# A change to a kernel

A Trainium2 kernel in raw Bass. Each change is traced through the code before it is run; then its result is given, and at the end why.

## The inputs

From the reference program:

~~~python
kernel_name = 'mk_gnn_preln_d1_gnn_r16_673c24'
~~~

The reference program's inputs, by name, type and shape:

~~~text
x: float32 [1024, 512]
src: int32 [16384]
dst: int32 [16384]
L0_gnn_cond: float32 [16, 256, 512]
L0_gnn_bn_w: float32 [512]
L0_gnn_bn_b: float32 [512]
L0_gnn_gcn_in_w: float32 [512, 512]
L0_gnn_gcn_in_b: float32 [512]
L0_gnn_gcn_out_w: float32 [512, 512]
L0_gnn_gcn_out_b: float32 [512]
L0_gnn_Wq: float32 [4, 512, 512]
L0_gnn_Wk: float32 [4, 512, 512]
L0_gnn_Wv: float32 [4, 512, 512]
L0_gnn_Wo: float32 [4, 512, 512]
L0_gnn_ln2_w: float32 [4, 512]
L0_gnn_ln2_b: float32 [4, 512]
L0_gnn_ln3_w: float32 [4, 512]
L0_gnn_ln3_b: float32 [4, 512]
L0_gnn_geglu_w: float32 [4, 512, 4096]
L0_gnn_geglu_b: float32 [4, 4096]
L0_gnn_ffo_w: float32 [4, 2048, 512]
L0_gnn_ffo_b: float32 [4, 512]
~~~

## The kernel

This version passes the check below. Parts that the changes do not touch are left out, as marked.

~~~python
import concourse.bass as bass
from concourse import mybir
from contextlib import ExitStack
def gnn_preln_kernel(
    nc: bass.Bass,
    x: bass.AP,
    src: bass.AP,
    dst: bass.AP,
    condT: bass.AP,
    pieces: bass.AP,
    cols: bass.AP,
    rows: bass.AP,
    out: bass.AP,
):
# ... lines 15 to 22 left out
    P = 128
    N, D = x.shape
    NT, KC = N // P, D // P
# ... lines 26 to 28 left out
    E = src.shape[0] * src.shape[1]
    CHUNKS = E // P
    HALF = N // 2
# ... lines 32 to 36 left out
    COL = {"bn_w": 0, "bn_b": 4, "ln2_w": 8, "ln2_b": 24, "ln3_w": 40, "ln3_b": 56, "geglu_b": 72}
    EPS = 1e-5
    FLUSHES = 3
    FLUSH = (CHUNKS + NT - 1) // FLUSHES
    SLOTS = CHUNKS + NT
    RING = 8
    DIGIT, MID_LOW, MID_HIGH = 5776.0, 2880.0, 2880.0
    SHIFT, MINUS = 545.0, -238.5
    ROUND = 1.5 * 2.0 ** 23
    Q_SCALE = 0.125
    assert NT == GROUPS and L * 32 == 128 and FLUSH * FLUSHES == CHUNKS + NT - 1 and CHUNKS == P
    assert P * SHIFT * MINUS == -(MID_LOW + DIGIT * MID_HIGH) and FLUSH * P + 1 <= 2 * MID_LOW + 1
    assert (FLUSH * P + 1) * DIGIT - DIGIT * MID_HIGH - MID_LOW < 2.0 ** 24 and MID_LOW + DIGIT * MID_HIGH < 2.0 ** 24
    with ExitStack() as ctx:
        def sb(name, shape, dt, where=ctx):
            return where.enter_context(nc.sbuf_tensor(name, shape, dt))
        def sem(name):
            return ctx.enter_context(nc.semaphore(name))
        stage = sb("stage", [P, 2, 1024], f32)
        oT_hi = sb("oT_hi", [P, PAIRS, P], f32r)
        oT_lo = sb("oT_lo", [P, PAIRS, P], f32r)
        o_full = sb("o_full", [P, PAIRS, P], f32)
        full = sb("full", [P, 2, D], f32)
        bias_row = sb("bias_row", [P, D], f32)
        cols_sb = sb("cols_sb", [P, cols.shape[1]], f32)
        ident = sb("ident", [P, P], f32)
        mhalf = sb("mhalf", [P, NT], f32)
        stats = sb("stats", [P, 2, 6], f32)
        mv = sb("mv", [P, 2], f32)
        veps = sb("veps", [P, 1], f32)
        rstd = sb("rstd", [P, 1], f32)
        nmx = sb("nmx", [P, 2], f32)
        rsum = sb("rsum", [P, 2], f32)
        rinv = sb("rinv", [P, 2], f32)
        deg = sb("deg", [P, NT], f32)
        dinv = sb("dinv", [P, NT], f32)
        bn = sb("bn", [P, 8], f32)
        x_stats = sb("x_stats", [P, NT, 6], f32)
        x_mv = sb("x_mv", [P, NT, 2], f32)
        x_veps = sb("x_veps", [P, NT], f32)
        x_rstd = sb("x_rstd", [P, NT], f32)
        index = sb("index", [P, 1], f32)
        need = sb("need", [P, 1], f32)
        x_nm = sb("x_nm", [P, NT], f32)
        first_c = sb("first_c", [P, 1], f32)
        start_c = sb("start_c", [P, NT], f32)
        def overlay(*uses):
            made = []
            for use in uses:
                with ExitStack() as where:
                    made.append([sb(*one, where) for one in use])
            big = max(sum(size(one) for one in use) for use in uses)
            ctx.enter_context(nc.sbuf_tensor(f"room_of_{uses[0][0][0]}", [P, big], mybir.dt.int8))
            return made
        def size(one):
            n = 2 if one[2] in (f16, i16) else 4
            for d in one[1][1:]:
                n *= d
            return n
        (h,), (oh_s, oh_d, iota0, iota1, shift, minus, before, ones16, ind, ge, per_col, need_row), (_, raw0) = overlay(
            [("h", [P, NT, D], f32)],
            [("oh_s", [P, RING, P], f16), ("oh_d", [P, RING, HALF], f16), ("iota0", [P, SLOTS + 1], f16),
             ("iota1", [P, HALF], f16), ("shift", [P, HALF], f16), ("minus", [P, P], f16),
             ("before", [P, P], f16), ("ones16", [P, P], f16), ("ind", [P, NT, P], f16),
             ("ge", [P, SLOTS], f16), ("per_col", [P, NT], f16), ("need_row", [P, P], f16)],
            [("over_h", [P, 2, 1024], f32), ("raw0", [P, 2, 1024], f32)])
        (w_hi,), (_, dig_h, xs_a) = overlay(
            [("w_hi", [P, 4, KC, D], f32r)],
            [("over_wq_hi", [P, KC, D], f32), ("dig_h", [P, NT, HALF], f32), ("xs_a", [P, NT // 2, D], f32)])
        (w_lo,), (_, dig_l, xs_b) = overlay(
            [("w_lo", [P, 4, KC, D], f32r)],
            [("over_wq_lo", [P, KC, D], f32), ("dig_l", [P, NT, HALF], f32), ("xs_b", [P, NT // 2, D], f32)])
        (at_hi,), cond, xT3 = overlay(
            [("at_hi", [P, NT, N], f32r)],
            [(f"cond{s}_{part}", [P, KC, 2 * M], f32r) for s in range(2) for part in ("hi", "lo")],
            [(f"xT3{s}_{part}", [P, KC, HALF], f32r) for s in range(2) for part in ("hi", "lo")])
        cond_hi, cond_lo, xT3_hi, xT3_lo = cond[0::2], cond[1::2], xT3[0::2], xT3[1::2]
        (at_lo,), (counts,), (z1, x1), (v_hi, v_lo), (wg_hi, wg_lo) = overlay(
            [("at_lo", [P, NT, N], f32r)],
            [("counts", [P, NT, N], f32)],
            [("z1", [P, NT, D], f32), ("x1", [P, NT, D], f32)],
            [("v_hi", [P, 2, 4, D], f32r), ("v_lo", [P, 2, 4, D], f32r)],
            [("wg_hi", [P, 2, KC, 2, 256], f32r), ("wg_lo", [P, 2, KC, 2, 256], f32r)])
        (x0T,), (oh_s2, oh_d2), (at16,), (xs_2,), (kT_hi, kT_lo, pT), (wf_hi, wf_lo) = overlay(
            [("x0T", [P, KC, N], f32)],
            [("oh_s2", [P, RING, P], f16), ("oh_d2", [P, RING, HALF], f16)],
            [("at16", [P, NT, N], i16)],
            [("xs_2", [P, NT, D], f32)],
            [("kT_hi", [P, 2 * M], f32r), ("kT_lo", [P, 2 * M], f32r),
             ("pT", [P, 4, 2, P], f32r)],
            [("wf_hi", [P, 2, 2, D], f32r), ("wf_lo", [P, 2, 2, D], f32r)])
        (d_low, d_high), (xs_hi,), (at16b,), (pe_, pn, q_sb, z2, xT2_hi, xT2_lo), (f0_hi, f0_lo) = overlay(
            [("d_low", [P, CHUNKS, 32], f16), ("d_high", [P, CHUNKS, 32], f16)],
            [("xs_hi", [P, NT, D], f32r)],
            [("at16b", [P, NT, N], i16)],
            [("p_exp", [P, 2, M], f32), ("p_norm", [P, 2, M], f32), ("q_sb", [P, D], f32),
             ("z2", [P, D], f32), ("xT2_hi", [P, KC, P], f32r), ("xT2_lo", [P, KC, P], f32r)],
            [("f0_hi", [P, 2, N], f32r), ("f0_lo", [P, 2, N], f32r)])
        (xs_lo,), (z3,), (f1_hi, f1_lo) = overlay(
            [("xs_lo", [P, NT, D], f32r)],
            [("z3", [P, NT, D], f32)],
            [("f1_hi", [P, 2, N], f32r), ("f1_lo", [P, 2, N], f32r)])
        (ends_i, low_i, pay, d5, pos, chunk, lane, nchunk, srt, bank_i), (qbd_hi, qbd_lo), (gel, ff) = overlay(
            [("ends_i", [P, 2, CHUNKS], i32), ("low_i", [P, CHUNKS], i32), ("pay", [P, 2, CHUNKS], f32),
             ("d5", [P, 2, CHUNKS], f16), ("pos", [P, CHUNKS], f32), ("chunk", [P, CHUNKS], f32),
             ("lane", [P, CHUNKS], f32), ("nchunk", [P, CHUNKS], f32), ("srt", [P, 4, SLOTS], f32), ("bank_i", [P, SLOTS], i32)],
            [("qbd_hi", [P, PAIRS, 2, P], f32r), ("qbd_lo", [P, PAIRS, 2, P], f32r)],
            [("gel", [P, 2, D], f32), ("ff", [P, 2, D], f32)])
        yT_hi = w_hi[:, 1:3].rearrange("p a c n -> p (a c n)").rearrange("p (k n) -> p k n", n=N)
        yT_lo = w_lo[:, 1:3].rearrange("p a c n -> p (a c n)").rearrange("p (k n) -> p k n", n=N)
        f_hi, f_lo = [f0_hi, f1_hi], [f0_lo, f1_lo]
        pos_in = dig_h[:, 0:2, :].rearrange("p a (c n) -> p (a c) n", n=P)
        strip = ind[:, :, :].rearrange("p b n -> p (b n)")[:, 0:HALF + 3 * P]
        one_of = [ind[:, 3, :], ind[:, 7, :]]
# ... lines 151 to 156 stand in the diff
        sums = ps[:, :, :].rearrange("p a n -> p (a n)")
        K_BANK, V_BANK, S_BANK, T_BANK, PV_BANK, X_BANK, Y_BANK = 0, 1, 2, 3, 4, 6, 7
        at_s = nc.dram_tensor("at_s", [P, NT * N], i16, kind="Internal").ap()
        res_s = nc.dram_tensor("res_s", [N, D], f32, kind="Internal").ap()
        x_in = [sem("x_in0"), sem("x_in1")]
        cols_in, ends_in, row_in = sem("cols_in"), sem("ends_in"), sem("row_in")
        stage_in = [sem("stage_in0"), sem("stage_in1")]
        raw_in = sem("raw_in")
        res_out = [sem("res_out0"), sem("res_out1")]
        res_in = [sem("res_in0"), sem("res_in1")]
        at_out, at_in, out_done = sem("at_out"), sem("at_in"), sem("out_done")
        waited = sem("waited")
        const_ok, iota_ok, before_ok = sem("const_ok"), sem("iota_ok"), sem("before_ok")
        ends_ok, ind_ok, d5_ok, pay_ok = sem("ends_ok"), sem("ind_ok"), sem("d5_ok"), sem("pay_ok")
        col_mm, col_ok, upto_ok, n_mm, need_ok = (sem("col_mm"), sem("col_ok"), sem("upto_ok"), sem("n_mm"),
# ... lines 172 to 177 stand in the diff
        rs = sem("rs")
        x_ln, x_rs, x1_ok = sem("x_ln"), sem("x_rs"), sem("x1_ok")
        x0_ok, res_ok, x0_mm, x0T_ok = sem("x0_ok"), sem("res_ok"), sem("x0_mm"), sem("x0T_ok")
        bn_ok, bnf_ok, y_hi, y_lo = sem("bn_ok"), sem("bnf_ok"), sem("y_hi"), sem("y_lo")
        c_hi, c_lo = sem("c_hi"), sem("c_lo")
        oh_ok, sign_ok, oh_used, a_hi, a_lo = sem("oh_ok"), sem("sign_ok"), sem("oh_used"), sem("a_hi"), sem("a_lo")
        a_round, a_digit, a_low, a_add, a_dec = (sem("a_round"), sem("a_digit"), sem("a_low"), sem("a_add"),
                                                 sem("a_dec"))
        xs_lo_odd, agg_half = sem("xs_lo_odd"), sem("agg_half")
        deg_mm, deg_ok, dinv_ok = sem("deg_mm"), sem("deg_ok"), sem("dinv_ok")
        g_mm, xs_ok, xs_hi_ok, xs_lo_ok, agg_mm, gcn_ok = (
            sem("g_mm"), sem("xs_ok"), sem("xs_hi_ok"), sem("xs_lo_ok"), sem("agg_mm"), sem("gcn_ok"))
        hT_mm = sem("hT_mm")
        w_hi_ok, w_ok = sem("w_hi_ok"), sem("w_ok")
        k_mm, k_hi_ok, k_ok = sem("k_mm"), sem("k_hi_ok"), sem("k_ok")
        v_mm, v_hi_ok, v_ok = sem("v_mm"), sem("v_hi_ok"), sem("v_ok")
        s_mm, mx_ok, exp_ok, rinv_ok, pn_ok = (sem("s_mm"), sem("mx_ok"), sem("exp_ok"), sem("rinv_ok"),
                                               sem("pn_ok"))
        t_mm, pT_hi_ok, pT_ok, pv_mm = sem("t_mm"), sem("pT_hi_ok"), sem("pT_ok"), sem("pv_mm")
        z2_ok, t2_mm, full2_ok, x2_hi_ok, x2_ok = (sem("z2_ok"), sem("t2_mm"), sem("full2_ok"),
                                                   sem("x2_hi_ok"), sem("x2_ok"))
        q_mm, q_ok, qt_mm, qb_hi_ok, qb_ok, qb_zero = (sem("q_mm"), sem("q_ok"), sem("qt_mm"),
                                                       sem("qb_hi_ok"), sem("qb_ok"), sem("qb_zero"))
        o_part_ok = sem("o_part_ok")
        o_hi_ok, o_ok, wo_mm, h_att, z3_ok, h_bias = (sem("o_hi_ok"), sem("o_ok"), sem("wo_mm"),
                                                      sem("h_att"), sem("z3_ok"), sem("h_bias"))
        t3_mm, full3_ok, x3_hi_ok, x3_ok = sem("t3_mm"), sem("full3_ok"), sem("x3_hi_ok"), sem("x3_ok")
        u_mm, gel_ok, ff_ok, f_hi_ok, f_ok, ffo_mm, h_ffo = (
            sem("u_mm"), sem("gel_ok"), sem("ff_ok"), sem("f_hi_ok"), sem("f_ok"), sem("ffo_mm"),
            sem("h_ffo"))
        block = ctx.enter_context(nc.Block())
        def wait_apart(eng, on, value):
            eng.wait_ge(on, value)
            eng.sem_inc(waited, 1)
        def bits(ap):
            return ap.bitcast(f32)
        T3_BANK = [6, 6, 1, 1, 0, 0, 4, 5]
        def step_bank(j, a, s, v):
            return (6, 1)[v] if isinstance(j, int) and (j, a, s) == (0, 0, 0) else 2 * (s % 2) + v
        def attn_place(part, which, half):
            return (w_hi, w_lo)[part][:, which, 2 * half:2 * half + 2, :].rearrange("p k n -> p (k n)")
        def up_place(part, a, r):
            return (wg_hi, wg_lo)[part][:, a, 2 * r:2 * r + 2].rearrange("p k v n -> p (k v n)")
        def mlp_place(part, j, a, s):
            if s == 0:
                return (wf_hi, wf_lo)[part][:, a].rearrange("p c n -> p (c n)")
            if s == 3 or (isinstance(j, int) and 2 * j + a == MG - 1):
                return attn_place(part, j, a)
            return up_place(part, 1 - a, s - 1)
        @block.sync
        def _(sp):
            sp.dma_start(ends_i[:, 0, :], src).then_inc(ends_in, 16)
            sp.dma_start(ends_i[:, 1, :], dst).then_inc(ends_in, 16)
# ... lines 231 to 235 left out
            def piece(n, slot, first=False):
                if not first:
                    sp.wait_ge(w_ok, n - 1)
                sp.dma_start(stage[:, slot, :], pieces[n]).then_inc(stage_in[slot], 16)
# ... lines 240 to 250 left out
            sp.wait_ge(oh_used, CHUNKS + FLUSH * FLUSHES)
# ... lines 252 to 296 left out
        def _(pool):
# ... lines 298 to 305 left out
            pool.iota(iota0[:, :], pattern=[[1, SLOTS + 1]], base=0, channel_multiplier=0,
# ... lines 307 to 318 left out
            def w_low(n, slot, hi, lo):
                pool.wait_ge(w_hi_ok, n + 1)
                pool.tensor_tensor(lo, stage[:, slot, :], bits(hi), ALU.subtract).then_inc(w_ok, 1)
            def d_apart(which, out):
                pool.tensor_tensor(out[:, :, :], d5[:, which, :].unsqueeze(2).broadcast_to([P, CHUNKS, 32]),
                                   iota0[:, 0:32].unsqueeze(1).broadcast_to([P, CHUNKS, 32]),
# ... lines 325 to 327 left out
            d_apart(0, d_low)
# ... lines 329 to 334 left out
            pool.tensor_tensor(x_nm[:, :], x_mv[:, :, 0], x_rstd[:, :], ALU.mult).then_inc(x_rs, 1)
            pool.wait_ge(x_rs, 3)
            pool.tensor_scalar(x_nm[:, :], x_nm[:, :], -1.0, None, ALU.mult).then_inc(x_rs, 1)
# ... lines 338 to 420 left out
        def _(act):
            def w_high(n, slot, place):
                wait_apart(act, stage_in[slot], 8 * n + (16 if slot == 0 else 8))
                act.activation(place, stage[:, slot, :], ACT.Copy).then_inc(w_hi_ok, 1)
            def cond_high(n, slot, part, raw):
                act.activation(cond_hi[slot][:, 2 * part:2 * part + 2, :].rearrange("p k n -> p (k n)"), raw[:, part, :],
# ... lines 427 to 432 left out
            for b in range(NT):
                last = act.activation(upto[:, b, :], before[:, :], ACT.Identity, scale=deg[:, b:b + 1])
            last.then_inc(upto_ok, 1)
            act.wait_ge(n_mm, 1)
            act.activation(need[0:NT, :], ps[0:NT, 1, 0:1], ACT.Copy, scale=1.0 / P, bias=(P - 1) / 2 / P)\
                .then_inc(need_ok, 1)
            act.wait_ge(need_ok, 1)
            act.activation(need[0:NT, :], need[0:NT, :], ACT.Copy, bias=ROUND).then_inc(need_ok, 1)
            act.wait_ge(need_ok, 2)
            act.activation(need_row[0:NT, :], need[0:NT, 0:1].broadcast_to([NT, P]), ACT.Copy, bias=-ROUND)\
                .then_inc(need_ok, 1)
            def d_square(place, n, apart):
                act.wait_ge(d_apart_ok, apart)
                act.activation(place, place, ACT.Square).then_inc(d_sq_ok, 1)
            def d_equal(place, n):
                act.wait_ge(d_sq_ok, n)
                act.activation(place, place, ACT.Relu, bias=1.0, scale=-1.0).then_inc(d_oh_ok, 1)
            d_square(d_low[:, :, :], 1, 1)
            d_equal(d_low[:, :, :], 1)
            def z1_of(t):
                act.wait_ge(x_rs, 4)
                act.activation(z1[:, t, :], x1[:, t, :], ACT.Identity, scale=x_rstd[:, t:t + 1],
                               bias=x_nm[:, t:t + 1]).then_inc(x0_ok, 1)
            def x0T_of(t):
                act.wait_ge(x0_mm, t + 1)
                act.activation(x0T[:, :, t * P:(t + 1) * P],
                               ps[:, 4 + t % 4, :].rearrange("p (k n) -> p k n", n=P), ACT.Relu)\
                    .then_inc(x0T_ok, 1)
            def y_of(k):
# ... lines 462 to 464 left out
                act.activation(full[:, :, :].rearrange("p a n -> p (a n)"), x0T[:, k, :], ACT.Identity,
                               scale=bn[:, k:k + 1], bias=bn[:, KC + k:KC + k + 1]).then_inc(bnf_ok, 1)
# ... lines 467 to 473 left out
            def xs_of_g(t):
                act.wait_ge(g_mm, t + 1)
                act.activation(xs_of(0, t), ps[:, 4 + t % 4, :], ACT.Identity, scale=dinv[:, t:t + 1])\
                    .then_inc(xs_ok, 1)
                xs_high(0, t)
            def sign(c):
                if c >= RING:
                    act.wait_ge(oh_used, c - RING + 1)
                act.activation(oh_d[:, c % RING, 0:SLOTS + 1], iota0[:, :], ACT.Sign, bias=nchunk[:, c:c + 1])\
# ... lines 483 to 485 left out
            for c in range(CHUNKS):
# ... lines 487 to 490 left out
                    x0T_of(c - 12)
                if 16 <= c < 20:
                    d_square(d_high[:, 32 * (c - 16):32 * (c - 15), :], c - 14, 2)
                if c in (20, 21, 26, 27):
                    n = (20, 21, 26, 27).index(c)
                    d_equal(d_high[:, 32 * n:32 * n + 32, :], n + 2)
                if 22 <= c < 26:
                    x0T_of(c - 18)
                if c in (32, 34):
                    w_high((c - 32) // 2, (c - 32) // 2, attn_place(0, 0, (c - 32) // 2))
                if c in (46, 53, 60, 67):
                    y_of((c - 46) // 7)
                if c in (47, 54, 61, 68):
                    y_high((c - 47) // 7)
                if c in range(86, 123, 6):
                    t = (c - 86) // 6
                    if t == 0:
                        act.wait_ge(dinv_ok, 1)
                    xs_of_g(t)
            xs_of_g(NT - 1)
            def a_digits(f):
                place = [counts[:, t, HALF:N] if f == 0 else dig_h[:, t, :] for t in range(NT)]
                def fix(t):
                    act.wait_ge(a_round, NT * f + t + 1)
                    act.activation(place[t], place[t], ACT.Copy, bias=-ROUND).then_inc(a_digit, 1)
                def cut_at(t):
                    if f == 2:
                        act.wait_ge(a_acc, 2 * t + 2)
                    act.activation(place[t], ps[:, t, :], ACT.Copy, bias=ROUND, scale=1 / DIGIT).then_inc(a_round, 1)
                def high(t):
                    act.wait_ge(a_dec, t + 1)
                    act.activation(at_hi[:, t, :], at16[:, t, :], ACT.Copy).then_inc(a_hi, 1)
                act.wait_ge(oh_used, CHUNKS + FLUSH * (f + 1))
                for t in range(NT):
                    cut_at(t)
                    if t and not (f == 2 and t in (4, 6)):
                        fix(t - 1)
                    if f == 2 and t in (3, 5):
                        fix(t)
                        high(t // 2 - 1)
                fix(NT - 1)
                if f == 2:
                    for t in range(2, NT):
# ... lines 534 to 544 stand in the diff
            act.wait_ge(agg_half, 1)
            act.wait_ge(raw_in, 16)
            for part in range(2):
                cond_high(0, 0, part, raw0)
            act.wait_ge(at_out, 16)
            with act.Fori(0, L) as l:
                def raw_here(n):
                    wait_apart(act, raw_in, 16 * GROUPS * l + 16 * n + 16)
                def v_high(u, mc, slot, bank=V_BANK):
                    act.wait_ge(v_mm, u + 1)
                    act.activation(v_hi[:, slot, mc, :], ps[:, bank, :], ACT.Copy).then_inc(v_hi_ok, 1)
                def k_high(u):
                    act.wait_ge(k_mm, u + 1)
                    act.activation(kT_hi[:, :], ps[:, K_BANK, :], ACT.Copy).then_inc(k_hi_ok, 1)
                def x2_high(g):
                    act.wait_ge(full2_ok, g + 1)
                    act.activation(xT2_hi[:, :, :].rearrange("p k n -> p (k n)"), full[:, 0, :], ACT.Copy)\
                        .then_inc(x2_hi_ok, 1)
                def q_copy(g):
                    act.wait_ge(q_mm, g + 1)
                    act.activation(q_sb[:, :], ps[:, Y_BANK, :], ACT.Copy, scale=Q_SCALE).then_inc(q_ok, 1)
                def q_high(g):
                    act.wait_ge(qt_mm, g + 1)
                    for e in range(2):
                        r = slice(64 * e, 64 * e + 64)
                        last = act.activation(
                            qbd_hi[r, :, :, r],
                            ps[r, X_BANK, :].rearrange("d (p b n) -> d p b n", p=PAIRS, b=2), ACT.Copy)
                    last.then_inc(qb_hi_ok, 1)
                def o_high(g):
                    act.wait_ge(o_part_ok, 2 + PAIRS * g + PAIRS)
                    act.activation(oT_hi[:, :, :], o_full[:, :, :], ACT.Copy).then_inc(o_hi_ok, 1)
                def x3_high(t):
                    act.wait_ge(t3_mm, NT * l + t + 1)
                    wait_apart(act, x3_ok, NT * l + t + 1)
                    for k in range(KC):
                        last = act.activation(full[:, t % 2, k * P:(k + 1) * P],
                                              ps[:, T3_BANK[t], k * P:(k + 1) * P], ACT.Identity,
                                              scale=cols_sb[:, bass.ds(COL["ln3_w"] + KC * l + k, 1)],
                                              bias=cols_sb[:, bass.ds(COL["ln3_b"] + KC * l + k, 1)])
                    last.then_inc(full3_ok, 1)
                    act.wait_ge(full3_ok, NT * l + t + 1)
                    act.activation(xT3_hi[t // 4][:, :, t % 4 * P:(t % 4 + 1) * P],
                                   full[:, t % 2, :].rearrange("p (k n) -> p k n", n=P), ACT.Copy)\
                        .then_inc(x3_hi_ok, 1)
                def unit(u, g, p, par, last=False, first=False, opens_last=False):
                    act.wait_ge(mx_ok, u + 1)
                    for b in range(2):
                        e = act.activation(pe_[:, b, :], ps[:, S_BANK, b * M:(b + 1) * M], ACT.Exp,
                                           bias=nmx[:, b:b + 1], accum_out=rsum[:, b:b + 1])
# ... lines 595 to 611 left out
                    if p == 1 and last:
                        for r in range(2):
                            w_high(FIRST_PIECES + PIECES * l + r, r, up_place(0, 0, r))
# ... lines 615 to 656 left out
                def gelu(j, a, s, weights=True):
                    b = COL["geglu_b"] + 32 * l + 16 + 4 * j + 2 * a + s % 2
                    wait_apart(act, u_mm, 32 * l + 8 * j + 4 * a + s + 1)
                    act.activation(gel[:, s % 2, :], ps[:, step_bank(j, a, s, 1), :], ACT.Gelu,
                                   bias=cols_sb[:, bass.ds(b, 1)]).then_inc(gel_ok, 1)
                    if weights:
                        w_high(FIRST_PIECES + PIECES * l + 8 * j + 4 * a + 2 + s, s % 2, mlp_place(0, j, a, s))
# ... lines 664 to 704 left out
        def _(dve):
# ... lines 706 to 723 left out
            dve.tensor_scalar(blk_i, ends_i[:, 0, :], 7, None, ALU.logical_shift_right).then_inc(ends_ok, 1)
            dve.tensor_scalar(low_i[:, :], ends_i[:, 0, :], P - 1, None, ALU.bitwise_and).then_inc(ends_ok, 1)
            dve.tensor_scalar(d5_i[:, 0, :], ends_i[:, 1, :], 31, None, ALU.bitwise_and).then_inc(ends_ok, 1)
            dve.tensor_scalar(d5_i[:, 1, :], ends_i[:, 1, :], 5, None, ALU.logical_shift_right).then_inc(ends_ok, 1)
            dve.wait_ge(ends_ok, 1)
            for b in range(NT):
                last = dve.tensor_scalar(ind[:, b, :], blk_i, float(b), None, ALU.is_equal)
# ... lines 731 to 733 left out
            dve.tensor_scalar(pay[:, 0, :], ends_i[:, 1, :], 1.0, 0.5, ALU.add, ALU.mult).then_inc(pay_ok, 1)
            dve.tensor_scalar(pay[:, 1, :], low_i[:, :], 0.5, None, ALU.mult).then_inc(pay_ok, 1)
# ... lines 736 to 747 left out
            dve.tensor_scalar(start_c[:, :], ps[:, 1, NT:2 * NT], float(P), None, ALU.mult).then_inc(start_ok, 1)
# ... lines 749 to 751 left out
            for b in range(NT):
                last = dve.scalar_tensor_tensor(pos_in[:, b, :], ps[:, 2 + b // 4, b % 4 * P:(b % 4 + 1) * P],
                                                start_c[:, b:b + 1], ind[:, b, :], ALU.add, ALU.mult)
# ... lines 755 to 758 left out
            dve.tensor_scalar(chunk[:, :], pos[:, :], 1.0 / P, -(P - 1) / 2 / P, ALU.mult, ALU.add).then_inc(pos_ok, 1)
# ... lines 760 to 764 left out
            dve.scalar_tensor_tensor(lane[:, :], chunk[:, :], -float(P), pos[:, :], ALU.mult, ALU.add)\
                .then_inc(pos_ok, 1)
            dve.tensor_scalar(nchunk[:, :], chunk[:, :], -1.0, -0.5, ALU.mult, ALU.add).then_inc(pos_ok, 1)
            dve.wait_ge(pos_ok, 7)
            dve.memset(strip[:, 0:3 * P], 0.0).then_inc(strip_ok, 1)
            dve.tensor_scalar(strip[:, 3 * P:], iota1[:, :], index[:, 0:1], None, ALU.is_equal).then_inc(strip_ok, 1)
            dve.tensor_scalar(one_of[1], iota1[:, 0:P], index[:, 0:1], DIGIT, ALU.is_equal, ALU.mult)\
# ... lines 772 to 786 left out
            def batch_scale():
# ... lines 788 to 790 left out
                dve.tensor_tensor(sc, x_rstd[:, 0:KC], cols_sb[:, COL["bn_w"]:COL["bn_w"] + KC], ALU.mult)\
                    .then_inc(bn_ok, 1)
                dve.wait_ge(bn_ok, 1)
                dve.tensor_tensor(sh, x_mv[:, 0:KC, 0], sc, ALU.mult).then_inc(bn_ok, 1)
                dve.wait_ge(bn_ok, 2)
                dve.tensor_tensor(sh, cols_sb[:, COL["bn_b"]:COL["bn_b"] + KC], sh, ALU.subtract).then_inc(bn_ok, 1)
            def scatter(c):
                if c >= RING:
                    dve.wait_ge(oh_used, c - RING + 1)
                for a, place in enumerate((oh_s[:, c % RING, :], oh_d[:, c % RING, 2 * P:3 * P])):
                    last = dve.tensor_scalar(place, iota0[:, 0:P], lane[:, c:c + 1], pay[:, a, c:c + 1],
                                             ALU.is_equal, ALU.mult)
                last.then_inc(oh_ok, 1)
            def cond_low(n, slot, part, raw):
                wait_apart(dve, c_hi, 2 * n + part + 1)
                place = slice(2 * part, 2 * part + 2)
                dve.tensor_tensor(cond_lo[slot][:, place, :].rearrange("p k n -> p (k n)"), raw[:, part, :],
                                  bits(cond_hi[slot][:, place, :].rearrange("p k n -> p (k n)")), ALU.subtract)\
# ... lines 809 to 812 left out
            def first_w_low(n):
                dve.wait_ge(w_hi_ok, n + 1)
                which = max(n - 2, 0) // 2
                dve.tensor_tensor(attn_place(1, which, n % 2), stage[:, n % 2, :], bits(attn_place(0, which, n % 2)),
                                  ALU.subtract).then_inc(w_ok, 1)
            def y_low(k):
                dve.wait_ge(y_hi, k + 1)
                dve.tensor_tensor(yT_lo[:, k, :], full[:, :, :].rearrange("p a n -> p (a n)"),
                                  bits(yT_hi[:, k, :]), ALU.subtract).then_inc(y_lo, 1)
            dve.wait_ge(pay_ok, 2)
            for c in range(CHUNKS):
                scatter(c)
                if c in range(14, 14 + 2 * NT, 2):
                    x_sum((c - 14) // 2)
                if c == 30:
                    batch_stats()
                if c == 38:
                    batch_scale()
                if c in (42, 44):
                    first_w_low((c - 42) // 2)
                if c in (50, 57, 64, 71):
                    y_low((c - 50) // 7)
                if c in range(92, 123, 6):
                    xs_low((c - 92) // 6)
                if c == 11:
                    dve.tensor_scalar(ge[0:NT, :], iota0[0:NT, 0:SLOTS], first_c[0:NT, 0:1], None, ALU.is_ge)\
                        .then_inc(ge_ok, 1)
                if c == 55:
                    dve.wait_ge(ge_mm, 1)
                    dve.tensor_scalar(bank_i[0:1, :], ps[0:1, 3, 0:SLOTS], float(HALF), -float(HALF),
                                      ALU.mult, ALU.add).then_inc(bank_ok, 1)
                if c == 78:
                    dve.wait_ge(deg_mm, 1)
                    for q in range(4):
                        last = dve.tensor_scalar(deg[32 * q:32 * q + 32, :], ps[0:32, 2, q:32:4], 1.0, None, ALU.add)
                    last.then_inc(deg_ok, 1)
            to, of, w, upper = (srt[:, n, :] for n in range(4))
            to_1 = pay[:, :, :].rearrange("p a c -> p (a c)")[:, 0:SLOTS]
            dve.wait_ge(oh_used, CHUNKS)
            dve.tensor_copy(to, ps[:, 0, 0:SLOTS]).then_inc(srt_ok, 1)
            dve.tensor_copy(of, ps[:, 1, 0:SLOTS]).then_inc(srt_ok, 1)
            dve.wait_ge(srt_ok, 2)
            dve.tensor_tensor(to_1, ps[:, 0, 1:SLOTS + 1], to, ALU.subtract).then_inc(srt_ok, 1)
            dve.tensor_tensor(of, ps[:, 1, 1:SLOTS + 1], of, ALU.subtract).then_inc(srt_ok, 1)
            dve.wait_ge(srt_ok, 4)
            dve.tensor_scalar(upper, to_1, HALF + 1.0, None, ALU.is_ge).then_inc(srt_ok, 1)
            dve.tensor_scalar(w, to_1, 1.0, None, ALU.is_ge).then_inc(srt_ok, 1)
            dve.wait_ge(srt_ok, 6)
# ... lines 861 to 873 stand in the diff
                dve.wait_ge(a_digit, NT * f + t + 1)
                if f == 0:
                    dve.scalar_tensor_tensor(counts[:, t, 0:HALF], counts[:, t, HALF:N], -DIGIT, ps[:, t, :],
                                             ALU.mult, ALU.add).then_inc(a_low, 1)
                else:
                    dve.scalar_tensor_tensor(dig_l[:, t, :], dig_h[:, t, :], -DIGIT, ps[:, t, :],
                                             ALU.mult, ALU.add).then_inc(a_low, 1)
            def add_middle(t):
                low, high = counts[:, t, 0:HALF], counts[:, t, HALF:N]
                dve.wait_ge(a_low, NT + t + 1)
                dve.tensor_tensor(low, low, dig_l[:, t, :], ALU.add).then_inc(a_acc, 1)
                dve.tensor_tensor(high, high, dig_h[:, t, :], ALU.add).then_inc(a_acc, 1)
            def at_low(t, use=0):
                dve.wait_ge(a_hi, NT * use + t + 1)
                dve.tensor_tensor(at_lo[:, t, :], (at16, at16b)[use][:, t, :], bits(at_hi[:, t, :]), ALU.subtract)\
                    .then_inc(a_lo, 1)
            def add_last(t):
                low, high = slice(0, HALF), slice(HALF, N)
                dve.wait_ge(a_acc, 2 * t + 2)
                dve.scalar_tensor_tensor(at16[:, t, high], dig_h[:, t, :], FLUSHES * MID_HIGH, counts[:, t, high],
                                         ALU.add, ALU.add)
                dve.wait_ge(a_low, NT * FLUSHES - NT + t + 1)
                dve.scalar_tensor_tensor(at16[:, t, low], dig_l[:, t, :], FLUSHES * MID_LOW, counts[:, t, low],
                                         ALU.add, ALU.add).then_inc(a_dec, 1)
            for j in range(FLUSH * FLUSHES):
                one_hots(j)
                if j in (1, 4):
                    xs_low(6 + (j - 1) // 3)
                if j in (80, 83):
                    first_w_low(2 + (j - 80) // 3)
                if j >= FLUSH and j % FLUSH == 2 * RING - 1:
                    if j // FLUSH == 1:
                        for half in range(2):
                            dve.wait_ge(res_out[half], 16)
                    for t in range(NT):
                        take_low(j // FLUSH - 1, t)
                    if j // FLUSH == 2:
                        for t in range(NT):
                            add_middle(t)
            last = FLUSHES - 1
            take_low(last, 0)
            add_last(0)
# ... lines 916 to 934 left out
            def gcn(use):
                if use:
                    for half in range(2):
                        for t in range(half * NT // 2, (half + 1) * NT // 2):
                            dve.wait_ge(g_mm, NT * use + t + 1)
                            dve.tensor_scalar(xs_of(use, t), ps[:, t, :], dinv[:, t:t + 1], None, ALU.mult)\
# ... lines 941 to 946 left out
                for t in range(NT):
                    dve.wait_ge(agg_mm, NT * use + t + 1)
                    dve.scalar_tensor_tensor(h[:, t, :], ps[:, t, :], dinv[:, t:t + 1], bias_row[:, :],
                                             ALU.mult, ALU.add).then_inc(gcn_ok, 1)
# ... lines 951 to 958 left out
            with dve.Fori(0, L) as l:
                norm0 = 2 * NT * l
                def v_low(u, mc, slot, bank=V_BANK):
                    dve.wait_ge(v_hi_ok, u + 1)
                    dve.tensor_tensor(v_lo[:, slot, mc, :], ps[:, bank, :], bits(v_hi[:, slot, mc, :]),
# ... lines 964 to 968 left out
                def x2_full(g):
                    dve.wait_ge(t2_mm, g + 1)
                    for k in range(KC):
                        last = dve.tensor_scalar(full[:, 0, k * P:(k + 1) * P], ps[:, X_BANK, k * P:(k + 1) * P],
                                                 cols_sb[:, bass.ds(COL["ln2_w"] + KC * l + k, 1)],
                                                 cols_sb[:, bass.ds(COL["ln2_b"] + KC * l + k, 1)],
                                                 ALU.mult, ALU.add)
# ... lines 976 to 1000 left out
                def softmax(u):
# ... lines 1002 to 1004 left out
                    for b in range(2):
                        last = dve.tensor_scalar(pn[:, b, :], pe_[:, b, :], rinv[:, b:b + 1], None, ALU.mult)
# ... lines 1007 to 1042 left out
                def z3_of(g, k):
                    norm_wait(k)
                    dve.tensor_scalar(z3[:, g, :], h[:, g, :], mv[:, 0:1], rstd[:, 0:1],
                                      ALU.subtract, ALU.mult).then_inc(z3_ok, 1)
                    dve.wait_ge(z3_ok, GROUPS * l + g + 1)
                    dve.tensor_tensor(h[:, g, :], h[:, g, :], bias_row[:, :], ALU.add).then_inc(h_bias, 1)
                def z2_of(g, k):
                    norm_wait(norm0 + k)
                    dve.tensor_scalar(z2[:, :], h[:, g, :], mv[:, 0:1], rstd[:, 0:1],
                                      ALU.subtract, ALU.mult).then_inc(z2_ok, 1)
# ... lines 1053 to 1086 left out
                def mlp_step(j, a, s):
# ... lines 1088 to 1091 left out
                    dve.scalar_tensor_tensor(
                        ff[:, s % 2, :], ps[:, step_bank(j, a, s, 0), :],
                        cols_sb[:, bass.ds(COL["geglu_b"] + 32 * l + 4 * j + 2 * a + c, 1)],
                        gel[:, s % 2, :], ALU.add, ALU.mult).then_inc(ff_ok, 1)
# ... lines 1096 to 1129 left out
        def _(pe):
# ... lines 1131 to 1168 left out
            for c in range(CHUNKS):
                pe.wait_ge(sign_ok, c + 1)
                pe.wait_ge(oh_ok, c + 1)
                for a, code in enumerate((oh_s[:, c % RING, :], oh_d[:, c % RING, 2 * P:3 * P])):
                    last = pe.matmul(ps[:, a, 0:SLOTS + 1], code, oh_d[:, c % RING, 0:SLOTS + 1],
                                     start=(c == 0), stop=(c == CHUNKS - 1))
                last.then_inc(oh_used, 1)
                if 6 <= c < 10:
                    x_transpose(c - 6)
                if 16 <= c < 20:
                    x_transpose(c - 12)
                if c == 32:
                    pe.wait_ge(ge_ok, 1)
                    pe.matmul(ps[0:1, 3, 0:SLOTS], ones16[0:NT, 0:1], ge[0:NT, :], start=True, stop=True)\
                        .then_inc(ge_mm, 1)
                if c in range(36, 68):
                    if c == 36:
                        pe.wait_ge(d_oh_ok, 5)
                    for e in range(4 * (c - 36), 4 * (c - 36) + 4):
                        last = pe.matmul(ps[0:32, 2, 0:32], d_low[:, e, :], d_high[:, e, :], start=(e == 0),
                                         stop=(e == CHUNKS - 1))
                    if c == 67:
                        last.then_inc(deg_mm, 1)
                if c in range(76, 76 + 6 * NT, 6):
                    t = (c - 76) // 6
                    if t == 0:
                        pe.wait_ge(y_lo, KC)
                        pe.wait_ge(w_ok, 2)
                        pe.wait_ge(x0T_ok, NT)
                    if t >= 4:
                        pe.wait_ge(xs_ok, t - 3)
                    g_product(t, 4 + t % 4)
            def open_sums(f):
                for t in range(NT):
                    if f:
                        pe.wait_ge(a_low, NT * f - NT + t + 1)
                    pe.matmul(ps[:, t, :], minus[:, :], shift[:, :], start=True, stop=(f > 0))
                    if f == 0:
                        at = 3 * P - t % 4 * P
                        pe.matmul(ps[:, t, :], one_of[t // 4], strip[:, at:at + HALF], start=False, stop=True)
            pe.wait_ge(srt_ok, 8)
            pe.wait_ge(strip_ok, 3)
            pe.wait_ge(xs_ok, NT)
            pe.wait_ge(deg_ok, 1)
            pe.wait_ge(bank_ok, 1)
            pe.wait_ge(const_ok, 6)
            for j in range(FLUSH * FLUSHES):
                if j % FLUSH == 0:
                    open_sums(j // FLUSH)
                if j % RING == 0:
                    _, at = nc.values_load_multi_w_load_instructions(
# ... lines 1220 to 1226 stand in the diff
            def aggregate(use):
                def one(s, t):
                    r = slice(t * P, (t + 1) * P)
                    return product(ps[:, t, :], [(at_hi[:, s, r], at_lo[:, s, r], xs_hi[:, s, :], xs_lo[:, s, :])],
                                   first=(s == 0), last=(s == NT - 1))
                def has(s):
                    if use:
                        pe.wait_ge((xs_lo_ok, xs_lo_odd)[s % 2], (NT if s % 2 == 0 else 0) + s // 2 + 1)
                        pe.wait_ge(a_lo, NT + s + 1)
                    else:
                        pe.wait_ge(a_lo, s + 1)
                        pe.wait_ge(xs_lo_ok, s + 1)
                def free(t):
                    if use:
                        pe.wait_ge(xs_ok, NT * use + t + 1)
                    else:
                        pe.wait_ge(a_low, NT * FLUSHES - NT + t + 1)
                for s, tiles in ((0, range(0, 6)), (1, range(0, 6)), (0, range(6, NT)), (1, range(6, NT)),
                                 (2, range(NT)), (3, range(NT))):
                    has(s)
                    for t in tiles:
                        if s == 0:
                            free(t)
                        last = one(s, t)
                last.then_inc(agg_half, 1)
                for s in range(NT // 2, NT):
                    has(s)
                for t in range(NT):
                    for s in range(NT // 2, NT):
                        last = one(s, t)
                    last.then_inc(agg_mm, 1)
            aggregate(0)
            pe.wait_ge(gcn_ok, NT)
            with pe.Fori(0, L) as l:
                def k_product(u, p, slot):
                    r = slice(p * P, (p + 1) * P)
                    product(ps[:, K_BANK, :], [(w_hi[:, 1, k, r], w_lo[:, 1, k, r],
                                                cond_hi[slot][:, k, :], cond_lo[slot][:, k, :])
                                               for k in range(KC)]).then_inc(k_mm, 1)
                def v_product(u, mc, slot, bank=V_BANK):
                    if u is not None:
                        pe.wait_ge(v_ok, u)
                    r = slice(mc * P, (mc + 1) * P)
                    product(ps[:, bank, :], [(cond_hi[slot][:, k, r], cond_lo[slot][:, k, r],
# ... lines 1271 to 1289 left out
                def pv_product(u, p, slot):
                    pe.wait_ge(pT_ok, u + 1)
                    pe.wait_ge(o_part_ok, u + 1)
                    for b in range(2):
# ... lines 1294 to 1296 left out
                        pe.matmul(both, v_hi[:, slot, 2 * b, r], pT[:, 2 * b, :, :].rearrange("p t n -> p (t n)"),
                                  start=True, stop=False)
                        for c in range(2):
                            pe.matmul(upper, v_lo[:, slot, 2 * b + c, r], pT[:, 2 * b + c, 0, :],
                                      start=False, stop=False)
                        last = pe.matmul(both, v_hi[:, slot, 2 * b + 1, r],
# ... lines 1303 to 1463 left out
    P, L = 128, a["Wq"].shape[0]
# ... lines 1465 to 1496 left out
~~~

## The check

Each version is built for the chip and then run in the instruction-level simulator with its race detector on. The run must end, and the outputs must be finite and agree with the reference within bounds. A version can fail by a data race, a semaphore race, a deadlock, NaN or inf, wrong values, a read of memory that it has not written, or a refusal by the build. The simulator fills memory that was never written with NaN and refuses most reads of bytes that still belong to an earlier tile. The race detector takes semaphore waits and drains, with what follows from them, as order. Queue order serves between TensorE's matmuls and transposes, except in the row-tile case below; on another engine it does not order a compute instruction's write after an earlier compute instruction's read, whatever the distance. It also counts as data races, when nothing orders them, two engines on one PSUM bank and 32-partition quadrant, reads included; two matmuls from different row tiles of one tiling mode into one bank and quadrant; and two Pool instructions in which different Q7 cores both read or both write the same 16 partitions, the cores being counted from each operand's start partition. A wait on an engine's compute instruction covers its earlier compute instructions. Most reads of SBUF or PSUM bytes last written under another tensor's name are refused, padding included.

## Change 1, to the kernel above

~~~diff
--- before.py
+++ after.py
@@ -151,6 +151,14 @@
         upto = dig_l[:, 0, :].bitcast(f16).rearrange("p (b n) -> p b n", n=P)
         d5_i = dig_l[:, 1, 0:2 * CHUNKS].bitcast(i32).rearrange("p (a n) -> p a n", a=2)
         blk_i = dig_l[:, 2, 0:CHUNKS].bitcast(i32)
+        minus_of = ends_i[:, :, :].rearrange("p a c -> p (a c)")[:, 0:SLOTS].bitcast(f32)
+        minus_w = d_low[:, 0:2 * SLOTS // 32 + 1, :].rearrange("p a n -> p (a n)")[:, 0:2 * SLOTS].bitcast(f32)
+        def coded_by_scalar(j):
+            return j % 5 in (1, 3)
+        def codes_by_scalar(j):
+            return sum(coded_by_scalar(n) for n in range(j + 1))
+        def ring_of(j):
+            return (oh_s, oh_d) if j % (2 * RING) < RING else (oh_s2, oh_d2)
         def xs_of(use, t):
             return xs_2[:, t, :] if use else (xs_a, xs_b)[t // (NT // 2)][:, t % (NT // 2), :]
         ps = ctx.enter_context(nc.psum_tensor("ps", [P, 8, 512], f32))
@@ -172,6 +180,7 @@
                                                   sem("need_ok"))
         strip_ok, a_acc = sem("strip_ok"), sem("a_acc")
         start_mm, start_ok, rank_mm, pos_ok = sem("start_mm"), sem("start_ok"), sem("rank_mm"), sem("pos_ok")
+        code_ok = sem("code_ok")
         ge_ok, ge_mm, bank_ok, srt_ok = sem("ge_ok"), sem("ge_mm"), sem("bank_ok"), sem("srt_ok")
         d_apart_ok, d_sq_ok, d_oh_ok, b_ln, b_rs = sem("d_apart_ok"), sem("d_sq_ok"), sem("d_oh_ok"), sem("b_ln"), sem("b_rs")
         ln = sem("ln")
@@ -534,11 +543,23 @@
                         high(t)
             for half in range(2):
                 act.wait_ge(res_out[half], 16)
-            a_digits(0)
-            for n in range(2, 4):
-                w_high(n, n % 2, attn_place(0, 0, n % 2))
-            a_digits(1)
-            a_digits(2)
+            def code(j):
+                place = ring_of(j)[0][:, j % RING, :]
+                if j >= 2 * RING:
+                    act.wait_ge(oh_used, CHUNKS + j - 2 * RING + 1)
+                act.activation(place, iota0[:, 0:P], ACT.Square, bias=minus_of[:, j:j + 1]).then_inc(code_ok, 1)
+                act.wait_ge(code_ok, 2 * codes_by_scalar(j) - 1)
+                act.activation(place, place, ACT.Relu, scale=minus_w[:, j:j + 1], bias=srt[:, 2, j:j + 1])\
+                    .then_inc(code_ok, 1)
+            act.wait_ge(srt_ok, 10)
+            for f in range(FLUSHES):
+                for j in range(FLUSH * f, FLUSH * (f + 1)):
+                    if coded_by_scalar(j):
+                        code(j)
+                    if j == FLUSH + 30:
+                        for n in range(2, 4):
+                            w_high(n, n % 2, attn_place(0, 0, n % 2))
+                a_digits(f)
             act.wait_ge(xs_lo_ok, NT)
             for n in range(4, FIRST_PIECES):
                 w_high(n, n % 2, attn_place(0, (n - 2) // 2, n % 2))
@@ -861,13 +882,16 @@
             dve.scalar_tensor_tensor(to, upper, -float(HALF), to_1, ALU.mult, ALU.add).then_inc(srt_ok, 1)
             dve.scalar_tensor_tensor(w, upper, DIGIT - 1.0, w, ALU.mult, ALU.add).then_inc(srt_ok, 1)
             dve.wait_ge(srt_ok, 8)
+            dve.tensor_scalar(minus_of, of, -1.0, None, ALU.mult).then_inc(srt_ok, 1)
+            dve.tensor_scalar(minus_w, w, -1.0, None, ALU.mult).then_inc(srt_ok, 1)
             def one_hots(j):
                 n, slot = CHUNKS + j, j % RING
-                s_place, d_place = (oh_s, oh_d) if j % (2 * RING) < RING else (oh_s2, oh_d2)
+                s_place, d_place = ring_of(j)
                 if j >= 2 * RING:
                     dve.wait_ge(oh_used, n - 2 * RING + 1)
-                dve.tensor_scalar(s_place[:, slot, :], iota0[:, 0:P], of[:, j:j + 1], w[:, j:j + 1],
-                                  ALU.is_equal, ALU.mult)
+                if not coded_by_scalar(j):
+                    dve.tensor_scalar(s_place[:, slot, :], iota0[:, 0:P], of[:, j:j + 1], w[:, j:j + 1],
+                                      ALU.is_equal, ALU.mult)
                 dve.tensor_scalar(d_place[:, slot, :], iota1[:, :], to[:, j:j + 1], None, ALU.is_equal)\
                     .then_inc(oh_ok, 1)
             def take_low(f, t):
@@ -1220,7 +1244,9 @@
                         bank_i[0:1, j:j + RING], engines=[mybir.EngineType.PE], min_val=0, max_val=N // P * HALF - HALF,
                         skip_runtime_bounds_check_because="a count of blocks, 1 to 8, times 512 less 512")
                 n, slot = CHUNKS + j, j % RING
-                s_place, d_place = (oh_s, oh_d) if j % (2 * RING) < RING else (oh_s2, oh_d2)
+                s_place, d_place = ring_of(j)
+                if coded_by_scalar(j):
+                    pe.wait_ge(code_ok, 2 * codes_by_scalar(j))
                 pe.wait_ge(oh_ok, n + 1)
                 pe.matmul(sums[:, bass.ds(at[j % RING], HALF)], s_place[:, slot, :], d_place[:, slot, :],
                           start=False, stop=False, skip_group_check=True).then_inc(oh_used, 1)
~~~

### Trace

1. Hunks in order.
 - Views: `minus_of` on `ends_i`, `minus_w` on `d_low`; helpers `coded_by_scalar`, `codes_by_scalar`, `ring_of`.
 - One new semaphore, `code_ok`.
 - ScalarE: `code(j)` writes `oh_s`/`oh_s2` slots and reads `iota0`, `minus_of`, `minus_w`, `srt[:, 2]`. It is interleaved with `a_digits(f)`, and `w_high(2)`, `w_high(3)` move to j = FLUSH + 30.
 - VectorE: two writes, `minus_of` and `minus_w`, raise `srt_ok` to 10; the source one-hot is skipped for coded j.
 - TensorE: waits `code_ok` for coded j.

2. Sizes. The assert `CHUNKS == P` gives CHUNKS = 128. `[P, 2, 1024]` pieces viewed as `[KC, D]`, `bn` of 8 columns and a 512-wide PSUM row taking a whole tile of D columns agree on D = 512 and KC = 4. `T3_BANK` with eight entries and `min_val`/`max_val` in blocks of 512 agree on NT = 8, HALF = 512, N = 1024. SLOTS = 136, FLUSH = 135 // 3 = 45, RING = 8.

3. Arithmetic of the code. Square gives (lane - of)², at most 127² = 16129, inside fp16. Relu then gives relu(w - w·sq): w where sq = 0, and 0 where sq ≥ 1, for w = 0, 1 or 5776. `srt[:, 2, :]` is w, since `to, of, w, upper` are rows 0 to 3. ScalarE computes func(scale·in + bias) with [P,1] pointers, as its Trainium skill page states. The values and operand forms close.

4. `code_ok` counts. j = 1: codes 1, Square raises 1, the wait is for 1, Relu raises 2, TensorE waits 2. j = 3: codes 2, waits 3 and 4. j = 46: the codes up to 45 number 18, so 46 is the 19th, with waits 37 and 38. j = 133 is the last coded one (134 % 5 = 4): 27 groups of two give 54, with waits 107 and 108. Only ScalarE increments. These close.

5. Ring reuse. Can ScalarE overwrite a slot TensorE still reads? j = 1 to 13 write both rings first: `act.wait_ge(srt_ok, 10)` follows VectorE's `dve.wait_ge(oh_used, CHUNKS)`, so the scatter reads are over. j = 16 (16 % 5 = 1) waits `oh_used` ≥ 129, which is j = 0's matmul, the previous user of that slot. j = 133 waits 128 + 118 = 246, j = 117's matmul. `oh_s2` lies over `x0T`, whose reads on ScalarE in `y_of` precede `y_hi`, waited for in `y_low`, then `srt_ok`. Closed.

6. Deadlock. ScalarE codes j ≤ 44, then `a_digits(0)` waits `oh_used` ≥ 173, which needs j ≤ 44 only. VectorE runs to j = 60, whose wait is 128 + 45 = 173, then `take_low(0, t)`. TensorE's `open_sums(1)` at j = 45 waits `a_low`, fed by `a_digits(0)`. j = 46 on TensorE waits for `code(46)`, issued after `a_digits(0)`; that one needs `oh_used` ≥ 159, already reached. At j = 75 ScalarE does `w_high(2)` and `w_high(3)`; VectorE wants `w_hi_ok` ≥ 3 at j = 80. ScalarE's preceding `code(73)` needs `oh_used` ≥ 186, j = 57. No cycle here. The `res_out` wait now stands before `code(1)`; its DMA lines are left out, so nothing is built on it.

7. `minus_of`. The bytes are 544 of the 1024 of `ends_i`, under that name. VectorE's last printed reads of `ends_i` are ended by `dve.wait_ge(pay_ok, 2)`. `qbd_hi` overlays the same bytes, and when it is zeroed is left out, so that stays open and carries no weight.

8. `minus_w`. The slice takes 272 // 32 + 1 = 9 rows, 288 fp16, cut to 272, as fp32 136 elements: bytes 0 to 543 of `d_low`. Are the `d_low` readers done? TensorE's degree matmuls end at c = 67 with `deg_mm`, and VectorE waits for it at c = 78. As a dead `d_low` this is ordered.

9. Who else owns bytes 0 to 543? The overlay is `(d_low, d_high), (xs_hi,), (at16b,), ...`, each use entered at the same base. `d_low` is first in its use, and `xs_hi` is alone in its own, `[P, NT, D]` at 16384 bytes. So `minus_w` covers `xs_hi[:, 0, 0:136]`. Is `xs_hi` already live when VectorE writes `minus_w`?

10. `xs_of_g(t)` on ScalarE runs at c = 86, 92, ... 122 and once after the loop, and each calls `xs_high(0, t)`. VectorE calls `xs_low(0)` at c = 92. The bodies of `xs_high` and `xs_low` are left out, but the reader is printed: `aggregate(0)` multiplies by `xs_hi[:, s, :]` and `xs_lo[:, s, :]`, gated by `xs_lo_ok`. The high part of tile 0 is therefore produced during the chunk loop, and the printed calls with use 0 are the only visible producers.

11. VectorE writes `minus_w` after `dve.wait_ge(srt_ok, 8)`, after the whole chunk loop, so after `xs_low(0)`. No printed line rewrites `xs_hi[:, 0, :]` before `aggregate(0)`: `xs_of_g(NT - 1)` touches tile 7. So at s = 0 TensorE reads `xs_hi[:, 0, 0:136]`, whose bytes were last written as `d_low`, holding -w.

12. Is it a race before it is a refused read? ScalarE's `xs_hi` write precedes VectorE's `xs_low(0)`. VectorE's own read at c = 92 is before `scatter(127)`, whose `oh_ok` TensorE consumes before the `oh_used` VectorE waits for; so the overwrite is ordered after it. The later TensorE read follows `code_ok`, which follows `srt_ok` ≥ 10. All accesses are ordered, so the race detector has no case here. ScalarE's reads of `minus_w` at j = 1 to 133 are of bytes still under `d_low`, and pass.

13. Weighing. Codes, ring reuse and progress close. The overwrite of `xs_hi[:, 0, 0:136]` happens on every schedule, and the first matmuls of `aggregate(0)` then read bytes belonging to another tensor's name; the check refuses that before wrong values could be compared. The forecast is a refused read of another tile's data, with wrong values as the lesser alternative.

Verdict before the run: it reads memory that it has not written, or goes out of bounds (chance of passing: 4 in 100).

### Result

The version read memory that it had not written, or went out of bounds.

~~~text
RuntimeError: Attempt to read data for sbuf tensor xs_hi (id: 92) accessed memory that's potentially conflicting with
  - d_low (line 52, 
~~~

## Trying a fix

Steps 9 to 11 found this fault: `minus_w` lies on the first 544 bytes of `d_low`, which `xs_hi` overlays, matching the message's `xs_hi` (id: 92) read against `d_low` (line 52); the message is cut there. It needs a dead home: `srt[:, 3, :]`, called `upper`, holds 136 fp32 values, last read before `srt_ok` reaches 8.

~~~diff
--- before.py
+++ after.py
@@ -153,5 +153,5 @@
         blk_i = dig_l[:, 2, 0:CHUNKS].bitcast(i32)
         minus_of = ends_i[:, :, :].rearrange("p a c -> p (a c)")[:, 0:SLOTS].bitcast(f32)
-        minus_w = d_low[:, 0:2 * SLOTS // 32 + 1, :].rearrange("p a n -> p (a n)")[:, 0:2 * SLOTS].bitcast(f32)
+        minus_w = srt[:, 3, :]
         def coded_by_scalar(j):
             return j % 5 in (1, 3)
~~~

`xs_hi` keeps its bytes. VectorE waits `srt_ok` 8, which ends both reads of `upper`, before writing -w there, and ScalarE waits for 10. No space and no count changes. The row lives beside `of` and `w`, read through the same loop. The remaining risk is the left-out zeroing of `qbd_hi` and `qbd_lo` over these bytes and over `minus_of`, likely placed after the loop, or a later fault that the refused read hid. Chance of passing: 88 in 100.

The patched version passed the check.

The run confirms that the refusal goes away and that no later fault was hidden behind it; the patched version was not run on a chip. The patch cures the fault: -w no longer shares bytes with `xs_hi`. It adds no wait and no space, and gives up only the old content of `upper`, which no printed line reads again. That the zeroing of `qbd_hi` and `qbd_lo` comes after the loop was a guess at left-out lines, marked as likely.

## Why change 1 failed

The rule is the check's: most reads of SBUF or PSUM bytes last written under another tensor's name are refused, this matmul's read of `xs_hi` among them.

Before the change `d_low` had no printed write after its degree matmuls, so `xs_hi` could take over its bytes. The one-hots took their scalars from `srt`, outside that overlay.

A chip would be harmed too: the code has the aggregation multiply by -w in 136 of tile 0's 512 columns on every partition. Not run on a chip.

The trace in hindsight. The forecast was right, by the right cause. Step 9 decided it by asking which other use owns bytes 0 to 543, and steps 10 and 11 argued that `xs_hi` is live when `minus_w` is written.

The `code_ok` waits (37 and 38 for j = 46, 107 and 108 for j = 133) and the `oh_used` waits (129, 246, 186) recount as stated.

Steps 10 to 12 rest partly on the left-out bodies of `xs_high` and `xs_low`; the message confirms the overlap. Step 7 left open the zeroing of `qbd_hi` over `minus_of`. The patched version keeps `minus_of` there and passes, so in the simulator that doubt closes, as does progress in step 6.

To carry over. When a change stores a new value in a view of a dead buffer inside an overlay, compare the span from the new write to the last read of the new value with the first write and the last read of every other use of those bytes, not only with the old owner's last read.
